# A change to a kernel

A Trainium2 kernel in Tile for eight cores. Each change is traced through the code before it is run; then its result is given, and at the end why.

## The inputs

From the reference program:

~~~python
kernel_name = 'mk_conv_preact_d2_conv_nchw64_r2_425499'
~~~

The reference program's inputs, by name, type and shape, before any split over the cores:

~~~text
x: bfloat16 [16, 32, 128, 128]
L0_conv_att_w1: bfloat16 [17, 32]
L0_conv_bn_gamma: bfloat16 [17]
L0_conv_bn_beta: bfloat16 [17]
L0_conv_att_w2: bfloat16 [4, 17]
L0_conv_weight: bfloat16 [4, 32, 1, 3, 3]
L0_conv_conv1_w: bfloat16 [32, 32]
L0_conv_conv1_b: bfloat16 [32]
L1_conv_w_hidden: bfloat16 [192, 32]
L1_conv_w_dw: bfloat16 [192, 1, 3, 3]
L1_conv_norm_w: bfloat16 [64]
L1_conv_norm_b: bfloat16 [64]
L1_conv_w_out: bfloat16 [32, 64]
~~~

## The kernel

This version passes the check below.

~~~python
import numpy as np
import ml_dtypes
import concourse.bass as bass
import concourse.tile as tile
from concourse import mybir
from concourse.libnrt import (
    PhysicalAddress,
    get_dma_mask_from_physical,
    logical_to_physical_core_id,
)
F32 = mybir.dt.float32
BF16 = mybir.dt.bfloat16
AF = mybir.ActivationFunctionType
ALU = mybir.AluOpType
AX = mybir.AxisListType
GN_EPS = 1e-5
LN_EPS = 1e-5
BN_EPS = 1e-5
def input_shard_spec():
    return {"x": (("core_a", "core_b", "hbm"), None, None, None)}
def _dft_tables():
    py, px = np.meshgrid(np.arange(8), np.arange(8), indexing="ij")
    aq, ak, ci = [], [], []
    done = set()
    for ky in range(8):
        for kx in range(8):
            if (ky, kx) in done:
                continue
            done.add((ky, kx))
            done.add(((-ky) % 8, (-kx) % 8))
            th = 2 * np.pi * (ky * py + kx * px) / 8
            re, im = np.cos(th).ravel(), -np.sin(th).ravel()
            if ky % 4 == 0 and kx % 4 == 0:
                aq.append(re)
                ak.append(re)
                ci.append(re / 64)
                continue
            aq += [re, im, re, im]
            ak += [re, im, im, re]
            ci += [2 * re / 64, -2 * re / 64, 2 * im / 64, 2 * im / 64]
    pad = 128 - len(aq)
    z = [np.zeros(64)] * pad
    return np.array(aq + z), np.array(ak + z), np.array(ci + z)
def _constants():
    aq, ak, ci = _dft_tables()
    fq = np.concatenate([aq.T, aq.T], 0)
    fk = np.concatenate([ak.T, ak.T], 0)
    blk = np.kron(np.eye(2), np.ones((64, 64)))
    cent = np.eye(128) - blk / 64
    ones = np.kron(np.eye(2), np.ones((64, 32))) / 64
    bf = np.concatenate([fq, fk, ci, cent, ones, np.eye(128)], 1)
    sel = np.kron(np.ones((4, 4)), np.eye(32)) / 4
    f32 = np.concatenate([sel, np.eye(128)], 1)
    return bf.astype(ml_dtypes.bfloat16), f32.astype(np.float32)
def kernel(tc, ins, outs):
    nc = tc.nc
    out = outs[0]
    x = ins["x"]
    cbf_np, cf_np = _constants()
    cbf_d = nc.inline_tensor(cbf_np, name="dft_consts")
    cf_d = nc.inline_tensor(cf_np, name="sel_consts")
    import contextlib
    with contextlib.ExitStack() as es:
        E = es.enter_context
        const = E(tc.tile_pool(name="const", bufs=1))
        big = E(tc.tile_pool(name="big", bufs=2))
        mid = E(tc.tile_pool(name="mid", bufs=2))
        work = E(tc.tile_pool(name="work", bufs=3))
        small = E(tc.tile_pool(name="small", bufs=2))
        psum = E(tc.tile_pool(name="ps", bufs=1, space=bass.MemoryType.PSUM))
        dram = E(tc.tile_pool(name="dram", bufs=1, space=bass.MemoryType.DRAM))
        turn = [0]
        def ps(bank=None):
            if bank is None:
                bank = turn[0]
                turn[0] = (bank + 1) % 8
            return psum.tile([128, 512], F32, name=f"ps{bank}", tag=f"ps{bank}")
        gath = dram.tile([16, 32, 128, 128], BF16, name="gath")
        x4 = [mid.tile([128, 4, 10, 128], BF16, name="x4", tag="x4") for _ in range(2)]
        cbf = const.tile([128, cbf_np.shape[1]], BF16, name="cbf")
        cf = const.tile([128, 256], F32, name="cf")
        XS, XR, XW = 32 * 128 * 128, 128, 128
        xa = x[:, :, :, :]
        def load_x4(b):
            t = x4[b]
            def rows(s, g, n, r, k):
                off = xa.offset + b * XS + (s * 32 + g * 8 - 1 + r) * XR
                return bass.AP(xa.tensor, off, [[8 * XR, n], [128 * XR, 32], [1, k * XW]])
            for s in (1, 2):
                nc.sync.dma_start(t[:, s].rearrange("p r w -> p (r w)"), rows(s, 0, 4, 0, 10))
            nc.sync.dma_start(t[32:128, 0].rearrange("p r w -> p (r w)"), rows(0, 1, 3, 0, 10))
            nc.sync.dma_start(t[0:32, 0, 1:10].rearrange("p r w -> p (r w)"), rows(0, 0, 1, 1, 9))
            nc.sync.dma_start(t[0:96, 3].rearrange("p r w -> p (r w)"), rows(3, 0, 3, 0, 10))
            nc.sync.dma_start(t[96:128, 3, 0:9].rearrange("p r w -> p (r w)"), rows(3, 3, 1, 0, 9))
        eps = const.tile([128, 1], F32, name="eps")
        nc.vector.memset(eps[:], GN_EPS)
        for t in x4:
            nc.vector.memset(t[0:32, 0, 0, :], 0.0)
            nc.vector.memset(t[96:128, 3, 9, :], 0.0)
        load_x4(0)
        aw1_b = const.tile([32, 17], BF16, name="aw1_b")
        nc.scalar.dma_start(cf[:], cf_d[:, :])
        nc.scalar.dma_start(aw1_b[:], ins["L0_conv_att_w1"].rearrange("h c -> c h"))
        nc.scalar.preload_act_table_set("natural_log_exp_and_others")
        wk_b = const.tile([32, 37], BF16, name="wk_b")
        c1_b = const.tile([32, 32], BF16, name="c1_b")
        aw2_b = const.tile([17, 6], BF16, name="aw2_b")
        def col(name):
            return ins[name].rearrange("(h a) -> h a", a=1)
        nc.gpsimd.dma_start(c1_b[:], ins["L0_conv_conv1_w"][:, :])
        nc.gpsimd.dma_start(
            wk_b[:, 0:36].rearrange("c (k t) -> c k t", k=4),
            ins["L0_conv_weight"].rearrange("k c a i j -> c k (a i j)"),
        )
        nc.gpsimd.dma_start(wk_b[:, 36:37], col("L0_conv_conv1_b"))
        nc.gpsimd.dma_start(aw2_b[:, 0:4], ins["L0_conv_att_w2"].rearrange("k h -> h k"))
        nc.gpsimd.dma_start(aw2_b[:, 4:5], col("L0_conv_bn_gamma"))
        nc.gpsimd.dma_start(aw2_b[:, 5:6], col("L0_conv_bn_beta"))
        load_x4(1)
        nc.sync.dma_start(cbf[:], cbf_d[:, :])
        wh = const.tile([96, 2, 32], BF16, name="wh")
        wd = const.tile([96, 2, 9], BF16, name="wd")
        wo_b = const.tile([32, 64], BF16, name="wo_b")
        nwb_b = const.tile([64, 2], BF16, name="nwb_b")
        nc.gpsimd.dma_start(wh[:], ins["L1_conv_w_hidden"].rearrange("(h o) c -> o h c", h=2))
        nc.gpsimd.dma_start(
            wd[:], ins["L1_conv_w_dw"].rearrange("(h o) a i j -> o h (a i j)", h=2)
        )
        nc.gpsimd.dma_start(wo_b[:], ins["L1_conv_w_out"][:, :])
        nc.gpsimd.dma_start(nwb_b[:, 0:1], col("L1_conv_norm_w"))
        nc.gpsimd.dma_start(nwb_b[:, 1:2], col("L1_conv_norm_b"))
        fq, fk = cbf[:, 0:128], cbf[:, 128:256]
        ci = cbf[:, 256:320]
        cent = cbf[:, 320:448]
        ones = cbf[:, 448:512]
        identb = cbf[:, 512:640]
        sel, ident = cf[:, 0:128], cf[:, 128:256]
        def f32_of(t, name):
            f = const.tile(list(t.shape), F32, name=name)
            nc.scalar.copy(f[:], t[:])
            return f
        def l0_params():
            c1r = const.tile([32, 4, 32], F32, name="c1r")
            nc.scalar.copy(c1r[:], c1_b[:].unsqueeze(1).to_broadcast([32, 4, 32]))
            p = ps(4)
            nc.tensor.matmul(
                p[:, 0:32], c1r[:].rearrange("o g c -> o (g c)"), ident[0:32, 0:32], start=True, stop=True
            )
            c1T = const.tile([128, 32], F32, name="c1T")
            nc.scalar.copy(c1T[:], p[:, 0:32])
            wkf = f32_of(wk_b, "wkf")
            p = ps(5)
            nc.tensor.matmul(p[:, 0:37], sel[0:32, :], wkf[:], start=True, stop=True)
            wk = const.tile([128, 37], F32, name="wk")
            nc.scalar.activation(wk[:], p[:, 0:37], AF.Copy, scale=4.0)
            aw1 = f32_of(aw1_b, "aw1")
            aw2 = const.tile([17, 6], F32, name="aw2")
            nc.scalar.activation(aw2[:, 0:4], aw2_b[:, 0:4], AF.Copy, scale=1.0 / 30.0)
            nc.scalar.activation(aw2[:, 4:5], aw2_b[:, 4:5], AF.Copy, scale=float(1.0 / np.sqrt(1.0 + BN_EPS)))
            nc.scalar.copy(aw2[:, 5:6], aw2_b[:, 5:6])
            return c1T, wk, aw1, aw2
        def l1_params():
            whs = const.tile([96, 2, 9, 32], BF16, name="whs")
            for h in range(2):
                nc.gpsimd.tensor_tensor(
                    whs[:, h],
                    wh[:, h, :].unsqueeze(1).to_broadcast([96, 9, 32]),
                    wd[:, h, :].unsqueeze(2).to_broadcast([96, 9, 32]),
                    op=ALU.mult,
                )
            w1 = const.tile([96, 3, 192], BF16, name="w1")
            for h in range(2):
                p = ps(4 + h)
                for dy in range(3):
                    nc.tensor.matmul(
                        p[0:96, dy * 96 : dy * 96 + 96],
                        whs[:, h, dy * 3 : dy * 3 + 3, :].rearrange("o j c -> o (j c)"),
                        identb[0:96, 0:96],
                        start=True,
                        stop=True,
                    )
                nc.scalar.copy(
                    w1[:, :, h * 96 : h * 96 + 96],
                    p[0:96, 0:288].rearrange("p (d o) -> p d o", d=3),
                )
            p = ps(6)
            for h in range(2):
                O = slice(h * 64, h * 64 + 64)
                nc.tensor.matmul(p[O, 0:32], wo_b[:], identb[0:32, 0:32], start=True, stop=True,
                                 tile_position=(0, h * 64), skip_group_check=True)
                nc.tensor.matmul(p[O, 32:34], identb[0:64, 0:64], nwb_b[:], start=True, stop=True,
                                 tile_position=(0, h * 64), skip_group_check=True)
            nwr = const.tile([128, 34], F32, name="nwr")
            nc.scalar.copy(nwr[:], p[:, 0:34])
            wn = const.tile([128, 64], BF16, name="wn")
            wb = const.tile([128, 64], BF16, name="wb")
            for i, t in enumerate((wn, wb)):
                nc.gpsimd.memset(t[:], 0.0)
                for h in range(2):
                    P = slice(h * 64, h * 64 + 64)
                    nc.scalar.activation(
                        t[P, h * 32 : h * 32 + 32], nwr[P, 0:32], AF.Copy, scale=nwr[P, 32 + i : 33 + i]
                    )
            return w1, wn, wb
        def gn_scalars(stats, tag, bias=None, bank=None):
            mv = small.tile([128, 2], F32, name="mv", tag=tag + "mv")
            nc.vector.bn_aggr(mv[:], stats[:])
            if bias is not None:
                nc.vector.tensor_tensor(mv[:, 0:1], mv[:, 0:1], bias, op=ALU.add)
            nc.vector.scalar_tensor_tensor(
                mv[:, 1:2], mv[:, 0:1], mv[:, 0:1], mv[:, 1:2], op0=ALU.mult, op1=ALU.add
            )
            p = ps(bank)
            nc.tensor.matmul(p[:, 0:2], sel, mv[:], start=True, stop=True)
            yield
            me = small.tile([128, 2], F32, name="me", tag=tag + "me")
            nc.vector.tensor_copy(me[:], p[:, 0:2])
            var = small.tile([128, 2], F32, name="var", tag=tag + "var")
            nc.vector.scalar_tensor_tensor(
                var[:, 0:1], me[:, 0:1], me[:, 0:1], me[:, 1:2], op0=ALU.mult, op1=ALU.subtract
            )
            r = small.tile([128, 2], F32, name="rn", tag=tag + "rn")
            nc.scalar.activation(var[:, 1:2], var[:, 0:1], AF.Ln, scale=-1.0, bias=eps[:])
            nc.scalar.activation(r[:, 0:1], var[:, 1:2], AF.Exp, scale=-0.5)
            yield
            nc.vector.scalar_tensor_tensor(
                r[:, 1:2], me[:, 0:1], -1.0, r[:, 0:1], op0=ALU.mult, op1=ALU.mult
            )
            return me, r
        def l0_stats(b):
            st = small.tile([128, 8, 6], F32, name="st0", tag="st0")
            def chunk(i):
                s, g = (1, 2, 0, 3)[i // 2], i % 2
                nc.vector.bn_stats(
                    st[:, i, :],
                    x4[b][:, s, 1 + 4 * g : 5 + 4 * g, :].rearrange("p r w -> p (r w)"),
                )
            return st, chunk
        def l0_xn():
            xn = mid.tile([128, 4, 10, 130], BF16, name="xn", tag="xn", bufs=2)
            nc.gpsimd.memset(xn[:, :, :, 0:1], 0.0)
            nc.gpsimd.memset(xn[:, :, :, 129:130], 0.0)
            return xn
        def l0_norm(b, xn, r, s, eng):
            eng.tensor_scalar(
                xn[:, s, :, 1:129], x4[b][:, s], r[:, 0:1], r[:, 1:2], op0=ALU.mult, op1=ALU.add
            )
            if s == 0:
                eng.memset(xn[0:32, 0, 0, :], 0.0)
            elif s == 3:
                eng.memset(xn[96:128, 3, 9, :], 0.0)
        def l0_weights(me, r, bank):
            pooled = small.tile([128, 1], F32, name="pooled", tag="pooled")
            nc.vector.scalar_tensor_tensor(
                pooled[:], me[:, 0:1], r[:, 0:1], r[:, 1:2], op0=ALU.mult, op1=ALU.add
            )
            p = ps(bank)
            nc.tensor.matmul(
                p[0:17, 0:128], aw1[:], pooled[0:32, :].to_broadcast([32, 128]), start=True, stop=True
            )
            ab = small.tile([17, 128], F32, name="att_ab", tag="att_ab")
            nc.scalar.activation(ab[:], p[0:17, 0:128], AF.Relu, scale=aw2[:, 4:5], bias=aw2[:, 5:6])
            sg = small.tile([128, 2], F32, name="sg", tag="sg")
            nc.scalar.activation(sg[:, 0:1], pooled[:], AF.Exp, scale=-1.0)
            yield
            p = ps(bank + 1)
            nc.tensor.matmul(p[:, 0:4], ab[:], aw2[:, 0:4], start=True, stop=True)
            yield
            mx = small.tile([128, 1], F32, name="att_mx", tag="att_mx")
            nc.vector.reduce_max(mx[:], p[:, 0:4], axis=AX.X, negate=True)
            ex = small.tile([128, 4], F32, name="att_ex", tag="att_ex")
            nc.scalar.activation(ex[:], p[:, 0:4], AF.Exp, bias=mx[:], accum_out=sg[:, 1:2])
            yield
            tap = small.tile([128, 9, 4], F32, name="tap", tag="tap")
            nc.vector.tensor_tensor(
                tap[:],
                wk[:, 0:36].rearrange("p (k t) -> p t k", k=4),
                ex[:].unsqueeze(1).to_broadcast([128, 9, 4]),
                op=ALU.mult,
            )
            nc.vector.scalar_tensor_tensor(
                sg[:, 0:1], sg[:, 0:1], 1.0, sg[:, 1:2], op0=ALU.add, op1=ALU.mult
            )
            agg = small.tile([128, 9], F32, name="agg", tag="agg")
            nc.vector.reduce_sum(agg[:], tap[:], axis=AX.X)
            nc.vector.reciprocal(sg[:, 0:1], sg[:, 0:1])
            w0 = small.tile([128, 9, 32], BF16, name="w0", tag="w0")
            nc.vector.scalar_tensor_tensor(
                w0[:],
                c1T[:].unsqueeze(1).to_broadcast([128, 9, 32]),
                sg[:, 0:1],
                agg[:].unsqueeze(2).to_broadcast([128, 9, 32]),
                op0=ALU.mult,
                op1=ALU.mult,
            )
            return w0
        def l0_conv(b, xn, half, pt):
            r0 = half * 4
            for t in (9, 0, 1, 2, 3, 4, 5, 6, 7, 8):
                ky, kx = divmod(t, 3)
                for g in range(4):
                    P = slice(g * 32, g * 32 + 32)
                    for s in range(4):
                        if t == 9:
                            w, src = identb[P, g * 32 : g * 32 + 32], x4[b][P, s, r0 + 1 : r0 + 5, :]
                        else:
                            w, src = w0s[b][P, t, :], xn[P, s, r0 + ky : r0 + ky + 4, kx : kx + 128]
                        nc.tensor.matmul(
                            pt[g][s * 32 : s * 32 + 32, :],
                            w,
                            src,
                            start=(t == 9),
                            stop=(t == 8),
                            tile_position=(g * 32, s * 32),
                        )
                yield
        def l0_out(half, pt, y4, g):
            r0 = g * 8 + half * 4
            nc.scalar.activation(
                y4[:, r0 : r0 + 4, 1:129],
                pt[g][:].rearrange("p (r w) -> p r w", r=4),
                AF.Identity,
                bias=wk[:, 36:37],
            )
        def new_y4():
            y4 = mid.tile([128, 32, 130], BF16, name="y4", tag="y4")
            nc.gpsimd.memset(y4[:, :, 0:1], 0.0)
            nc.gpsimd.memset(y4[:, :, 129:130], 0.0)
            return y4, small.tile([128, 8, 6], F32, name="st1", tag="st1")
        def new_y3():
            y3 = big.tile([96, 16, 130, 8], BF16, name="y3", tag="y3")
            nc.gpsimd.memset(y3[:, :, 0, :], 0.0)
            nc.gpsimd.memset(y3[:, :, 129, :], 0.0)
            return y3
        def l0_yn(y4, r, yn, d, q, n, eng):
            dst = yn[d][:, q * 4 : (q + n) * 4].rearrange("p k r x -> p r k x")
            c0 = d + q * 32
            src = y4[:, :, c0 : c0 + 32 * n].rearrange("p r (k x) -> p r k x", x=8)
            eng.tensor_scalar(dst, src, r[:, 0:1], r[:, 1:2], op0=ALU.mult, op1=ALU.add)
            if d == 0 and q == 0:
                eng.memset(yn[0][:, 0, :, 0:1], 0.0)
            elif d == 2 and q + n == 4:
                eng.memset(yn[2][:, 15, :, 7:8], 0.0)
        def l0_gather(yn, y3, d, q, n, eng):
            K = slice(q * 4, (q + n) * 4)
            for s in range(4):
                eng.dma_start(
                    y3[d * 32 : d * 32 + 32, K, 1 + s * 32 : 33 + s * 32, :],
                    yn[d][s * 32 : s * 32 + 32, K],
                )
        def new_yn():
            return [mid.tile([128, 16, 32, 8], BF16, name="yn", tag=f"yn{d}", bufs=1) for d in range(3)]
        class Step:
            def __init__(self, y3, y4, z, band, cg):
                self.y3, self.y4, self.z, self.band, self.cg = y3, y4, z, band, cg
                self.qk = work.tile([128, 8, 128], BF16, name="qk", tag="qk", bufs=3)
            def conv_qk(self, jj):
                p = ps()
                for k in range(2):
                    for h in range(2):
                        r0 = (2 * jj + h) * 32 + self.band * 8
                        q = k * 2 + h
                        for dy in range(3):
                            for a in range(2):
                                nc.tensor.matmul(
                                    p[a * 64 : a * 64 + 64, q * 128 : q * 128 + 128],
                                    self.y3[:, self.cg * 4 + k * 2 + a, r0 + dy : r0 + dy + 8, :].rearrange(
                                        "p r x -> p (r x)"
                                    ),
                                    w1[:, dy, 0:128],
                                    start=(dy == 0),
                                    stop=(dy == 2),
                                    tile_position=(0, a * 64),
                                    skip_group_check=True,
                                )
                nc.scalar.copy(
                    self.qk[:, jj * 4 : jj * 4 + 4, :], p[:].rearrange("p (q c) -> p q c", q=4)
                )
            def conv_v(self):
                p = ps()
                for dy in range(3):
                    for jj in range(2):
                        for h in range(2):
                            r0 = h * 32 + self.band * 8 + dy + jj * 64
                            src = self.y3[:, self.cg * 4 : self.cg * 4 + 4, r0 : r0 + 8, :]
                            nc.tensor.matmul(
                                p[h * 64 : h * 64 + 64, jj * 256 : jj * 256 + 256],
                                w1[:, dy, 128:192],
                                src.rearrange("p k r x -> p k (r x)"),
                                start=(dy == 0 and jj == 0),
                                stop=(dy == 2),
                                tile_position=(0, h * 64),
                                skip_group_check=True,
                            )
                self.v = work.tile([128, 512], BF16, name="v", tag="v", bufs=5)
                nc.vector.tensor_copy(self.v[:], p[:])
            def dft(self):
                qp = [ps() for _ in range(2)]
                self.kp = [ps() for _ in range(2)]
                for i, (pp, f) in enumerate(((qp, fq), (self.kp, fk))):
                    for a in range(2):
                        P = slice(a * 64, a * 64 + 64)
                        nc.tensor.matmul(
                            pp[a][:].rearrange("p (q c) -> p q c", q=8),
                            f[P, :],
                            self.qk[P, :, i * 64 : i * 64 + 64],
                            start=True,
                            stop=True,
                            tile_position=(a * 64, 0),
                        )
                self.qh = work.tile([128, 2, 512], BF16, name="qh", tag="qh", bufs=2)
                for a in range(2):
                    nc.scalar.copy(self.qh[:, a, :], qp[a][:])
                self.prod = work.tile([128, 2, 512], BF16, name="prod", tag="prod", bufs=3)
            def products(self, a):
                nc.vector.tensor_tensor(
                    self.prod[:, a, :], self.kp[a][:], self.qh[:, a, :], op=ALU.mult
                )
            def inverse(self):
                p = ps()
                for jk in range(4):
                    for a in range(2):
                        c0 = jk * 128 + a * 64
                        for h in range(2):
                            h0 = jk * 128 + h * 64
                            nc.tensor.matmul(
                                p[h * 64 : h * 64 + 64, c0 : c0 + 64],
                                self.prod[:, a, h0 : h0 + 64],
                                ci,
                                start=True,
                                stop=True,
                                tile_position=(0, h * 64),
                                skip_group_check=True,
                            )
                self.ob = work.tile([128, 512], BF16, name="ob", tag="ob", bufs=3)
                nc.scalar.copy(self.ob[:], p[:])
            def center(self):
                oc = ps()
                for h in range(2):
                    H = slice(h * 64, h * 64 + 64)
                    nc.tensor.matmul(oc[H], cent[:, H], self.ob[:], start=True, stop=True,
                                     tile_position=(0, h * 64), skip_group_check=True)
                self.sq = work.tile([128, 512], BF16, name="sq", tag="sq", bufs=3)
                nc.scalar.activation(self.sq[:], oc[:], AF.Square)
                self.g = work.tile([128, 512], BF16, name="g", tag="g", bufs=3)
                nc.vector.tensor_tensor(self.g[:], oc[:], self.v[:], op=ALU.mult)
            def project(self):
                self.fin = ps()
                self.dp = ps()
                for dst, w, src in (
                    (self.dp[:, 0:256], wb[:], self.v),
                    (self.fin[:, 256:512], ones, self.sq),
                    (self.fin[:, 0:256], wn[:], self.g),
                ):
                    for jj in range(2):
                        O = slice(jj * 64, jj * 64 + 64)
                        nc.tensor.matmul(
                            dst[O], w, src[:, jj * 256 : jj * 256 + 256],
                            start=True, stop=True, tile_position=(0, jj * 64), skip_group_check=True,
                        )
                rs = work.tile([128, 256], F32, name="rs", tag="rs", bufs=2)
                nc.scalar.activation(rs[:], self.fin[:, 256:512], AF.Ln, bias=eps[:])
                nc.scalar.activation(rs[:], rs[:], AF.Exp, scale=-0.5)
                self.rs = rs
            def finish(self):
                t = work.tile([128, 256], F32, name="t", tag="t", bufs=2)
                nc.vector.tensor_tensor(t[:], self.fin[:, 0:256], self.rs[:], op=ALU.mult)
                nc.vector.tensor_tensor(t[:], t[:], self.dp[:, 0:256], op=ALU.add)
                b0, c0 = self.band * 8, self.cg * 32
                nc.gpsimd.tensor_tensor(
                    self.z[:, :, c0 : c0 + 32].rearrange("p r (k x) -> p k r x", k=4),
                    t[:].rearrange("p (k r x) -> p k r x", k=4, r=8),
                    self.y4[:, b0 : b0 + 8, 1 + c0 : 33 + c0].rearrange("p r (k x) -> p k r x", k=4),
                    op=ALU.add,
                )
        pieces = [(b, band) for b in range(2) for band in range(4)]
        def rows_of(t, band):
            return t.rearrange("o (s d r) w -> d s o (r w)", s=4, d=4)[band]
        def send(cc, i, z):
            b, band = pieces[i]
            zf = z[:].rearrange("p r w -> p (r w)")
            for arm in tc.SwitchCoreId([mybir.EngineType.Pool, mybir.EngineType.SP]):
                rank = arm.logical % 8
                node0 = arm.logical - rank
                phys = [
                    logical_to_physical_core_id(node0 + r, arm.node_id_4, trn_type="TRN2")
                    for r in range(8)
                ]
                masks = [0] + [get_dma_mask_from_physical(phys[r], phys[0]) for r in range(1, 8)]
                if rank == 0:
                    if i == 0:
                        cc.wait_entry_barrier(synchronizes=[gath[:]])
                    for k in range(4):
                        nc.sync.dma_start(rows_of(out[b], band)[k], zf[k * 32 : k * 32 + 32])
                    n = sum(m.bit_count() for m in masks)
                    cc.wait_inc(cc.sems[i], n, acquire=[gath[r] for r in range(2 + b, 16, 2)])
                    for r in range(1, 8):
                        nc.sync.dma_start(
                            rows_of(out[2 * r + b], band), rows_of(gath[2 * r + b], band)
                        )
                else:
                    pa = PhysicalAddress.from_phys(phys[0], node_id=arm.node_id_4)
                    cc.remote_dma(
                        rows_of(gath[2 * rank + b], band),
                        zf,
                        remote_sem=cc.sems[i],
                        pid=pa.pnc,
                        routing_id=pa.rid,
                        dma_engine_mask=masks[rank],
                    )
        ET = mybir.EngineType
        with tc.manual_schedule(engines={ET.PE, ET.Activation, ET.DVE, ET.SP}):
            def run(gen, fill=lambda: None):
                try:
                    while True:
                        next(gen)
                        fill()
                except StopIteration as e:
                    return e.value
            def take(gen, n):
                for _ in range(n):
                    next(gen)
            ys = [new_y4(), new_y4()]
            y3s = [new_y3(), new_y3()]
            xns = [l0_xn(), l0_xn()]
            c1T, wk, aw1, aw2 = l0_params()
            st0, chunk0 = l0_stats(0)
            st1, chunk1 = l0_stats(1)
            for i in range(8):
                chunk0(i)
            todo = [lambda i=i: chunk1(i) for i in range(8)]
            def fill():
                if todo:
                    todo.pop(0)()
            w0s = {}
            def l0_half(b, half, bank, order):
                p = [ps(bank + g) for g in range(4)]
                conv = l0_conv(b, xns[b], half, p)
                next(conv)
                yield
                run(conv)
                for g, k in zip(range(4), order):
                    yield
                    l0_out(half, p, ys[b][0], g)
                    nc.vector.bn_stats(ys[b][1][:, half * 4 + k, :], p[k][:])
            gn = gn_scalars(st0, "g0", bank=6)
            next(gn)
            fill()
            next(gn)
            fill()
            me, r = run(gn)
            att = l0_weights(me, r, 4)
            next(att)
            l0_norm(0, xns[0], r, 3, nc.gpsimd)
            l0_norm(0, xns[0], r, 0, nc.vector)
            l0_norm(0, xns[0], r, 2, nc.vector)
            next(att)
            half0 = l0_half(0, 0, 0, (1, 0, 3, 2))
            next(half0)
            l0_norm(0, xns[0], r, 1, nc.vector)
            next(att)
            fill()
            w0s[0] = run(att)
            half1 = l0_half(0, 1, 4, (1, 0, 3, 2))
            next(half0)
            take(half1, 2)
            while todo:
                fill()
            gn = gn_scalars(st1, "g0", bank=0)
            next(gn)
            run(half0)
            next(gn)
            take(half1, 2)
            me, r1 = run(gn)
            att = l0_weights(me, r1, 1)
            for s in range(3):
                l0_norm(1, xns[1], r1, s, nc.gpsimd)
            run(half1)
            next(att)
            gn1 = gn_scalars(ys[0][1], "g1", bias=wk[:, 36:37], bank=3)
            next(gn1)
            l0_norm(1, xns[1], r1, 3, nc.vector)
            next(att)
            next(gn1)
            next(att)
            w1, wn, wb = l1_params()
            _, r = run(gn1)
            y4 = ys[0][0]
            yn = new_yn()
            l0_yn(y4, r, yn, 0, 0, 2, nc.vector)
            l0_gather(yn, y3s[0], 0, 0, 2, nc.sync)
            l0_yn(y4, r, yn, 1, 0, 2, nc.vector)
            l0_gather(yn, y3s[0], 1, 0, 2, nc.gpsimd)
            w0s[1] = run(att)
            half0 = l0_half(1, 0, 4, (1, 0, 3, 2))
            half1 = l0_half(1, 1, 0, (1, 0, 3, 2))
            take(half0, 2)
            take(half1, 2)
            l0_yn(y4, r, yn, 2, 0, 2, nc.vector)
            l0_gather(yn, y3s[0], 2, 0, 2, nc.sync)
            for d in range(3):
                l0_yn(y4, r, yn, d, 2, 2, nc.vector)
                l0_gather(yn, y3s[0], d, 2, 2, nc.gpsimd if d == 1 else nc.sync)
            run(half0)
            run(half1)
            y4, sty = ys[1]
            turn[0] = 4
            with tc.collective(
                replica_groups=[list(range(8))], shared_outs=[gath[:]], sems=len(pieces)
            ) as cc:
                plan, zs = [], []
                for b, band in pieces:
                    zs.append(None)
                    for cg in range(4):
                        plan.append((len(zs) - 1, b, band, cg))
                steps = {}
                N = len(plan)
                for n in range(N + 3):
                    new = None
                    if n < N:
                        i, b, band, cg = plan[n]
                        if cg == 0:
                            zs[i] = work.tile([128, 8, 128], BF16, name="z", tag="z", bufs=3)
                        new = steps[n] = Step(y3s[b], ys[b][0], zs[i], band, cg)
                    prev, old, last = (steps.get(n - k) for k in (1, 2, 3))
                    if prev:
                        prev.dft()
                        prev.products(0)
                        prev.products(1)
                    if old:
                        old.inverse()
                    if new:
                        new.conv_qk(0)
                        new.conv_qk(1)
                    if old:
                        old.center()
                    if new:
                        new.conv_v()
                    if last:
                        last.project()
                        last.finish()
                        steps.pop(n - 3)
                        i, b, band, cg = plan[n - 3]
                        if cg == 3:
                            send(cc, i, zs[i])
                    if n == 0:
                        gn1 = gn_scalars(sty, "g1", bias=wk[:, 36:37])
                        next(gn1)
                        yn = new_yn()
                    if n == 1:
                        next(gn1)
                    if n == 2:
                        _, r = run(gn1)
                    if 2 <= n <= 13:
                        q, d = divmod(n - 2, 3)
                        l0_yn(y4, r, yn, d, q, 1, nc.vector)
                        if q % 2 == 1:
                            l0_gather(yn, y3s[1], d, q - 1, 2, nc.sync)
~~~

## The check

Each version is built for the chip and then run in the instruction-level simulator with its race detector on. The run must end, and the outputs must be finite and agree with the reference within bounds. A version can fail by a data race, a semaphore race, a deadlock, NaN or inf, wrong values, a read of memory that it has not written, or a refusal by the build. The simulator fills memory that was never written with NaN and refuses most reads of bytes that still belong to an earlier tile. Tile gives a tile its slot at its first write; tiles of one tag take their slots in the order in which the code first writes them, while other ready work may be reordered; a deadlock over slots is found when the kernel is built.

## Change 1, to the kernel above

~~~diff
--- before.py
+++ after.py
@@ -350,12 +350,17 @@
                 )
         def new_yn():
             return [mid.tile([128, 16, 32, 8], BF16, name="yn", tag=f"yn{d}", bufs=1) for d in range(3)]
+        bank = dict(q0=0, q1=1, k0=2, k1=3, inv=4, qk0=5, qk1=0, oc=1, v=6, fin=4, dp=7)
+        def next_banks():
+            b = dict(bank)
+            bank.update(q0=b["qk0"], q1=b["qk1"], inv=b["oc"], qk0=b["v"], qk1=b["qk0"], oc=b["qk1"],
+                        v=b["fin"], fin=b["oc"])
         class Step:
             def __init__(self, y3, y4, z, band, cg):
                 self.y3, self.y4, self.z, self.band, self.cg = y3, y4, z, band, cg
                 self.qk = work.tile([128, 8, 128], BF16, name="qk", tag="qk", bufs=3)
             def conv_qk(self, jj):
-                p = ps()
+                p = ps(bank["qk0" if jj == 0 else "qk1"])
                 for k in range(2):
                     for h in range(2):
                         r0 = (2 * jj + h) * 32 + self.band * 8
@@ -377,7 +382,7 @@
                     self.qk[:, jj * 4 : jj * 4 + 4, :], p[:].rearrange("p (q c) -> p q c", q=4)
                 )
             def conv_v(self):
-                p = ps()
+                p = ps(bank["v"])
                 for dy in range(3):
                     for jj in range(2):
                         for h in range(2):
@@ -393,10 +398,10 @@
                                 skip_group_check=True,
                             )
                 self.v = work.tile([128, 512], BF16, name="v", tag="v", bufs=5)
-                nc.vector.tensor_copy(self.v[:], p[:])
+                nc.scalar.copy(self.v[:], p[:])
             def dft(self):
-                qp = [ps() for _ in range(2)]
-                self.kp = [ps() for _ in range(2)]
+                qp = [ps(bank["q0"]), ps(bank["q1"])]
+                self.kp = [ps(bank["k0"]), ps(bank["k1"])]
                 for i, (pp, f) in enumerate(((qp, fq), (self.kp, fk))):
                     for a in range(2):
                         P = slice(a * 64, a * 64 + 64)
@@ -417,7 +422,7 @@
                     self.prod[:, a, :], self.kp[a][:], self.qh[:, a, :], op=ALU.mult
                 )
             def inverse(self):
-                p = ps()
+                p = ps(bank["inv"])
                 for jk in range(4):
                     for a in range(2):
                         c0 = jk * 128 + a * 64
@@ -433,9 +438,9 @@
                                 skip_group_check=True,
                             )
                 self.ob = work.tile([128, 512], BF16, name="ob", tag="ob", bufs=3)
-                nc.scalar.copy(self.ob[:], p[:])
+                nc.vector.tensor_copy(self.ob[:], p[:])
             def center(self):
-                oc = ps()
+                oc = ps(bank["oc"])
                 for h in range(2):
                     H = slice(h * 64, h * 64 + 64)
                     nc.tensor.matmul(oc[H], cent[:, H], self.ob[:], start=True, stop=True,
@@ -445,8 +450,8 @@
                 self.g = work.tile([128, 512], BF16, name="g", tag="g", bufs=3)
                 nc.vector.tensor_tensor(self.g[:], oc[:], self.v[:], op=ALU.mult)
             def project(self):
-                self.fin = ps()
-                self.dp = ps()
+                self.fin = ps(bank["fin"])
+                self.dp = ps(bank["dp"])
                 for dst, w, src in (
                     (self.dp[:, 0:256], wb[:], self.v),
                     (self.fin[:, 256:512], ones, self.sq),
@@ -604,7 +609,6 @@
             run(half0)
             run(half1)
             y4, sty = ys[1]
-            turn[0] = 4
             with tc.collective(
                 replica_groups=[list(range(8))], shared_outs=[gath[:]], sems=len(pieces)
             ) as cc:
@@ -615,20 +619,27 @@
                         plan.append((len(zs) - 1, b, band, cg))
                 steps = {}
                 N = len(plan)
-                for n in range(N + 3):
+                for n in range(N + 4):
                     new = None
                     if n < N:
                         i, b, band, cg = plan[n]
                         if cg == 0:
                             zs[i] = work.tile([128, 8, 128], BF16, name="z", tag="z", bufs=3)
                         new = steps[n] = Step(y3s[b], ys[b][0], zs[i], band, cg)
-                    prev, old, last = (steps.get(n - k) for k in (1, 2, 3))
+                    prev, old, last, done = (steps.get(n - k) for k in (1, 2, 3, 4))
                     if prev:
                         prev.dft()
+                    if old:
+                        old.inverse()
+                    if done:
+                        done.finish()
+                        steps.pop(n - 4)
+                        i, b, band, cg = plan[n - 4]
+                        if cg == 3:
+                            send(cc, i, zs[i])
+                    if prev:
                         prev.products(0)
                         prev.products(1)
-                    if old:
-                        old.inverse()
                     if new:
                         new.conv_qk(0)
                         new.conv_qk(1)
@@ -638,13 +649,9 @@
                         new.conv_v()
                     if last:
                         last.project()
-                        last.finish()
-                        steps.pop(n - 3)
-                        i, b, band, cg = plan[n - 3]
-                        if cg == 3:
-                            send(cc, i, zs[i])
+                    next_banks()
                     if n == 0:
-                        gn1 = gn_scalars(sty, "g1", bias=wk[:, 36:37])
+                        gn1 = gn_scalars(sty, "g1", bias=wk[:, 36:37], bank=bank["dp"])
                         next(gn1)
                         yn = new_yn()
                     if n == 1:
~~~

### Trace

1. Hunks in order.
 - New dict `bank` and function `next_banks()`, which permutes eight of its eleven names; k0, k1 and dp never move.
 - `conv_qk`, `conv_v`, `dft`, `inverse`, `center` and `project` name their PSUM tag through `bank` instead of the `turn` counter.
 - The v copy moves from DVE to ACT, and the ob copy from ACT to DVE.
 - `turn[0] = 4` is removed.
 - The loop runs to N + 4. `finish` and `send` move one trip later, onto `done`, between `inverse` and `products`; `products` follows them.
 - `next_banks()` closes each trip; gn1 takes `bank["dp"]`.

2. Names. Is `bank` shadowed or rebound? `ps`, `gn_scalars`, `l0_weights` and `l0_half` have their own parameter `bank`, local to each. The kernel scope never assigns it a second time, and `gn_scalars(..., bank=bank["dp"])` is evaluated in that scope. `b = dict(bank)` is a local snapshot, so `bank.update` uses old values throughout. No Python failure here.

3. Bank table by hand, as (q0,q1,inv,qk0,qk1,oc,v,fin), with k0=2, k1=3, dp=7:
 - n=0: 0,1,4,5,0,1,6,4
 - n=1: 5,0,1,6,5,0,4,1
 - n=2: 6,5,0,4,6,5,1,0
 - n=3: 4,6,5,1,4,6,0,5
 - n=4: 1,4,6,0,1,4,5,6
 - n=5: 0,1,4,5,0,1,6,4, which is n=0 again.
 The period is five, over banks 0, 1, 4, 5 and 6.

4. Can a bufs=1 PSUM tag deadlock under the fixed engine order? It cannot if each first write on PE comes after every reader of the previous tile in the written order. PE order per trip is dft, inverse, conv_qk(0), conv_qk(1), center, conv_v, project. At n=4:
 - q0=1: last held by qk0 of n=3, read by the ACT copy in n=3.
 - q1=4: qk1 of n=3, also an ACT copy.
 - inv=6: oc of n=3, read by Square and by the g product in n=3.
 - qk0=0: v of n=3, ACT copy in n=3.
 - qk1=1: q0 of this trip, read by the qh copy traced inside `dft`.
 - oc=4: q1 of this trip, also a qh copy.
 - v=5: fin of n=3, read by Ln in n=3 and by `done.finish()` earlier in this trip.
 - fin=6: inv of this trip, read by the ob copy.
 The symbolic update gives these same eight relations on every trip, since each rename points at the role just listed. No slot is requested ahead of its release.

5. Banks 2, 3 and 7. `kp` is written in `dft`, read by `products` after `finish` in the same trip, and rewritten next trip. dp=7 is written in `project` at n and read by `done.finish()` at n+1 before the next `project`. All readers precede the next writer.

6. Cross-engine cycle with the new DVE order: ob copy, two finish operations, two products, g.
 - The ob copy needs inverse on PE, which needs `prod` from the previous trip's products.
 - finish needs `rs`, whose Ln and Exp are the last ACT work traced in the previous trip for the step.
 - products need kp and the qh copies; ACT runs these first in the trip.
 - center on PE needs ob, ahead of all of that on DVE.
 - ACT order is qh, qk, qk, Square, v copy, Ln, Exp. Square needs center, and center needs only ob, sitting on DVE after nothing that waits for this trip's ACT. PE's conv_qk(1) needs its bank freed by the qh copy, which is first on ACT.
 The graph stays acyclic.

7. SBUF lifetimes one trip longer.
 - v: written at m, last read in `project` at m+3; bufs=5 covers four live.
 - rs: written at m+3, read at m+4 by finish, and the next rs is written after that; bufs=2 suffices.
 - sq, g and ob are read no later than m+3 as before; finish reads none of them.
 - prod is written at m+1 and read at m+2, bufs=3. qh is used within a trip.
 - t is read by the Pool add straight after, as before.
 - z: slot taken at the first Pool add in `finish`, not at the tile call. Piece i+3 waits for the send of piece i, traced well earlier.
 Nothing outgrows its count.

8. Operand legality. `nc.scalar.copy(self.v[:], p[:])` reads PSUM fp32 and writes SBUF bf16. `nc.vector.tensor_copy(self.ob[:], p[:])` does the same on VectorE. The Trainium skill's PSUM page allows both engines to read PSUM. g still has one PSUM input (oc), products one (kp), finish one each (fin, dp), which respects that page's limit of one PSUM tensor input per VectorE instruction.

9. Could two engines collide inside a PSUM bank? ACT's Square and DVE's g both read oc, and Ln reads fin while PE has written both halves. Each pair lies on one tile, where Tile orders same-bank accesses of two engines; across tiles of one tag the slot release orders them. The deferred finish reads fin after Ln, while PE's dft, inverse and conv_qk use other banks (n=1: 5,0,2,3,1,6,5 against fin of n=0 at 4). No overlap.

10. Accumulation bits with the new bank history. conv_v starts only at `dy == 0 and jj == 0`, per h. That matmul clears the bits over the bank and the quadrants of h, so jj=1 at dy=0 overwrites, whatever the bank held. conv_qk finishes each q group before the next start in the same quadrants. The projections and inverse are single-matmul groups. Old contents cannot leak in.

11. gn1 at bank 7. It is written at the end of n=0 and read by `me` at the end of n=1. The first `project` is at n=3, so no step asks for bank 7 in between. Earlier, bank 7 held half0's fourth tile, whose readers ended in `run(half0)`. With n=0 using banks 5, 0 and 6, the conv tiles on 0 to 7 are likewise already read. The removed `turn[0] = 4` has no consumer left, because every remaining `ps` call in the loop passes a bank.

12. Loop ends. At n=3 `done` is steps.get(-1), None; n=4 finishes step 0. A step is popped at n-4, so `last` at n-3 is still present. With N=32 the final trip n=35 has only `done` = step 31, and sends piece 7. The reassigned `i, b` are used by nothing later in the trip. All 32 steps are finished and eight pieces sent.

13. SP order. The first send moves from n=6 to n=7, before that trip's gather of d=2. On rank 0, `cc.wait_inc` then holds SP until the other ranks have sent piece 0. Their piece 0 uses batch 0 only, and their sends need nothing from rank 0's later gathers. Batch 1 reads begin at n=16, and the last gather is written at n=13, each read following its writer. Semaphore index and counts are untouched.

14. Weighing. The riskiest new access is the late read of `self.fin` in `done.finish()` against conv_v's reuse of that bank; `v=b["fin"]` takes the bank only after finish in the trip, which closes it. No fault was found, so the forecast is that the version builds, runs to the end and agrees with the reference.

Verdict before the run: it passes the check (chance of passing: 92 in 100).

### Result

The version passed the check.

## Why change 1 passed

A near version deadlocked:

~~~text
concourse.bass_interp.DeadlockException: Deadlock detected!
Tile ps0_1149 (needed by I-1153, InstMatmult from kernel.py::408) is waiting for a slot of tag 'ps0' (without tag= or offset=, a tile's tag is its name) of pool 'ps' (bufs=1); all of that tag's slots are held by ps0_1142.
If the tiles on a line above must be live at the same time, raise bufs= for their tag or give some of them another tag.
Core 0, ins I-1154, InstMatmult from kernel.py::408 deadlocked waiting for instruction I-1153, InstMatmult from kernel.py::408 to start in instruction I-1154
[cut]
~~~

From that version to this one:

~~~diff
--- before.py
+++ after.py
@@ -354,6 +354,6 @@
         def next_banks():
             b = dict(bank)
-            bank.update(q0=b["qk0"], q1=b["qk1"], k0=b["k0"], k1=b["k1"], inv=b["oc"], qk0=b["v"],
-                        qk1=b["qk0"], oc=b["qk1"], v=b["fin"], fin=b["oc"], dp=b["dp"])
+            bank.update(q0=b["qk0"], q1=b["qk1"], inv=b["oc"], qk0=b["v"], qk1=b["qk0"], oc=b["qk1"],
+                        v=b["fin"], fin=b["oc"])
         class Step:
             def __init__(self, y3, y4, z, band, cg):
@@ -652,5 +652,5 @@
                     next_banks()
                     if n == 0:
-                        gn1 = gn_scalars(sty, "g1", bias=wk[:, 36:37], bank=bank["oc"])
+                        gn1 = gn_scalars(sty, "g1", bias=wk[:, 36:37], bank=bank["dp"])
                         next(gn1)
                         yn = new_yn()
~~~

The place that broke in the near version is `gn1`, whose PSUM tile stays live across a whole trip. Its matmul is traced after `next_banks()` at n=0, and its reader `nc.vector.tensor_copy(me[:], p[:, 0:2])` only at the end of n=1. Each PSUM tag has one slot, so no tile of trip n=1 that this reader waits for, by data or through the fixed engine order, may use that bank. `bank=bank["dp"]` gives bank 7, which is next requested by `project` at n=3.

The near version passed `bank["oc"]`, which after the first rotation is bank 0. At n=1 `dft` takes q0=5 and q1=0, so its q1 matmul would wait for the `me` copy. That copy sits on DVE after both `products`, in the written order that `manual_schedule` fixes for PE, Activation and DVE. `products` need the qh copies, and the second of these needs q1: a cycle.

The message fits. Line 408, counted from the hunk headers, is the `dft` matmul, so the blocked ps0_1149 is q1 and the holder ps0_1142 is `gn1`'s tile, the one ps0 tile that the near version has and the passing version has not. The other differing lines only drop identity assignments for k0, k1 and dp.

The rule is the code's bufs=1 plus fixed engine order, confirmed by the message. In the rotation itself, `done.finish()` precedes `conv_v`, which reuses the fin bank.

On a chip. No chip run of this version is shown, and a pass in the simulator leaves that open.

The trace in hindsight. The forecast was right. Step 11 decided it: bank 7 is idle between the end of n=0 and `project` at n=3; step 4 closed the rotation.

Step 13 is false in "`cc.wait_inc` then holds SP": by default it executes nothing and holds no engine; rank 0's later reads of the acquired `gath` slices wait, and those are the DMAs that SP itself issues. Step 1 is false in "permutes": q0 and qk1 both take the old qk0, q1 and oc both the old qk1, inv and fin both the old oc. Step 9's "fin of n=0 at 4" names a tile never written, since `project` first runs at n=3. Step 6's "center needs only ob" is also false: `center` needs its bank too, which by step 4 is q1 of the same trip, freed by a qh copy on ACT; that copy comes first on ACT, so the graph stays acyclic.

Step 14 ranked the fin bank's reuse riskiest; the near run broke at `gn1`'s bank instead. The pass settles the slot-cycle doubts in the build.

To carry over. When PSUM tiles get named single-slot banks that rotate per loop trip, trace any side tile whose reader is a trip later against every bank requested before that reader in the fixed engine order.
